# Two-layer cross-attention network with feed-forward and gated experts on Trainium

A Trainium2 kernel in raw Bass, and a series of changes to it. Each change is traced through the code, then its result is given.

The kernel is written in raw engine blocks: sync issues the loads and stores, gpsimd splits weights into high and low fp16 halves, and the tensor, scalar and vector engines share the arithmetic. Layer 0 normalises and transposes 16 token tiles of 128 rows, runs 32 cross-attention steps (8 head groups by 4 chunks), and then a feed-forward part with a small expert path, chunk by chunk. Layer 1 runs `attn` once per tile, and the dense experts of tile `n - 1` are interleaved with the attention of tile `n`. The token tiles stay in `X`; matmul and transpose results pass through eight PSUM banks that are reused throughout. Only counting semaphores such as `n_turned`, `u_lo` and `a_qhi` order the engines, and most waits compute their count from the tile, step or chunk index.

## The inputs

The reference program's inputs, by name, type and shape:

~~~text
x: float32 [32, 64, 512]
ctx_4096: float32 [32, 64, 512]
L0_xattn_Wq: float32 [512, 4096]
L0_xattn_bq: float32 [4096]
L0_xattn_Wkv: float32 [512, 2048]
L0_xattn_bkv: float32 [2048]
L0_xattn_Wo: float32 [4096, 512]
L0_xattn_bo: float32 [512]
L0_ffn_gate_w: float32 [512, 8]
L0_ffn_up_w: float32 [512, 1024]
L0_ffn_down_w: float32 [1024, 512]
L0_ffn_fc1_w: float32 [512, 256]
L0_ffn_fc2_w: float32 [256, 512]
L0_ffn_expert_w: float32 [256, 256]
L0_ffn_ln_gamma: float32 [512]
L0_ffn_ln_beta: float32 [512]
L1_xattn_wq: float32 [512, 512]
L1_xattn_wk: float32 [128, 512]
L1_xattn_wv: float32 [128, 512]
L1_xattn_wo: float32 [512, 512]
L1_xattn_ln_w: float32 [512]
L1_ffn_W_gate: float32 [512, 8]
L1_ffn_b_gate: float32 [8]
L1_ffn_W_e: float32 [8, 512, 512]
L1_ffn_b_e: float32 [8, 512]
~~~

## The kernel

This version passes the check below. Parts that the changes do not touch are left out, as marked.

~~~python
from contextlib import ExitStack
import concourse.bass as bass
from concourse import mybir
F32 = mybir.dt.float32
F16 = mybir.dt.float16
U32 = mybir.dt.uint32
ACT = mybir.ActivationFunctionType
ALU = mybir.AluOpType
AX = mybir.AxisListType
ds = bass.ds
P = 128
D = 512
KC = D // P
NTOK = 32 * 64
NT = NTOK // P
NC = 4
CH = NTOK // NC
TC = CH // P
BC = CH // 64
NG = 8
HG = 4
HD1 = 16
INT = 1024
LAT = 256
NE = 8
EPS = 1e-5
WS = 64.0
UN = 1.0 / WS
UN2 = UN * UN
PS = 64.0
SC0 = UN2 * P ** -0.5
SC1 = UN2 * HD1 ** -0.5
PASSES = ((0, 0), (0, 1), (1, 0))
def w(eng, sem, value):
    if not (isinstance(value, int) and value <= 0):
        eng.wait_ge(sem, value)
def build(nc, x, ctxT, wB, biasB, bo, up, down, small0, fc2, gam, bet, wq1, wkv1, wo1, lnw, we, be, bg, out):
    with ExitStack() as stack:
        def sb(name, cols, dt=F16):
            return stack.enter_context(nc.sbuf_tensor(name, [P, cols], dt))[:, :]
        def sem(name):
            return stack.enter_context(nc.semaphore(name))
        banks = [stack.enter_context(nc.psum_tensor(f"bank{i}", [P, 512], F32))[:, :] for i in range(8)]
        banks16 = [b.bitcast(F16) for b in banks]
        X = sb("X", NT * D, F32).rearrange("p (t d) -> p t d", t=NT)
        CT = sb("CT", NC * 2 * KC * CH).rearrange("p (c s k n) -> p c s k n", c=NC, s=2, k=KC)
# ... lines 47 to 49 left out
        AW = sb("AW", 10240)
# ... lines 51 to 69 left out
        def parts(region, off, k, n):
            return region[:, off:off + 2 * k * n].rearrange("p (s k n) -> p s k n", s=2, k=k)
# ... lines 72 to 74 left out
        XT = R1.rearrange("p (c s k n) -> p c s k n", c=NC, s=2, k=KC)
        GW = 10240
# ... lines 77 to 81 left out
        V = R4[:, 7168:9216].rearrange("p (b s d) -> p b s d", b=BC, s=2)
# ... lines 83 to 98 left out
        TA, TF = parts(R4, 2048, KC, P), parts(R4, 3072, KC, P)
# ... lines 100 to 138 left out
        def alone(eng, sem_, value):
            eng.wait_ge(sem_, value)
            eng.sem_inc(waits_passed, 1)
        block = stack.enter_context(nc.Block())
        def conv_of_group(g, j):
            return 1 + j if isinstance(g, int) and g == 0 else 4 + 3 * g + j
        @block.sync
        def _(sp):
            sp.dma_start(X[:, 0:TC, :], x[0:CH, :].rearrange("(t p) d -> p t d", p=P)).then_inc(x_in, 16)
            def piece(k, src, conv_before):
                w(sp, w_lo, conv_before)
                n = src.shape[1]
                sp.dma_start(raw[:, kp(k), 0:n], src).then_inc(raw_in[kp(k)], 16)
            def kp(k):
                return k[1] if isinstance(k, tuple) else k % 2
            cuts = ((0, 2048), (2048, 3072), (3072, 5120))
            piece(0, ctxT[0], 0)
            piece(1, wB[0, :, 0:2048], 0)
            sp.dma_start(biases, biasB).then_inc(const_in, 16)
            sp.dma_start(lnwT, lnw).then_inc(const_in, 16)
            sp.dma_start(bob, bo.broadcast_to([P, D])).then_inc(const_in, 16)
            sp.dma_start(bgb, bg.broadcast_to([P, NE])).then_inc(const_in, 16)
            piece(2, wB[0, :, 2048:3072], 1)
            for c in range(1, NC):
                sp.dma_start(X[:, c * TC:(c + 1) * TC, :],
                             x[c * CH:(c + 1) * CH, :].rearrange("(t p) d -> p t d", p=P)).then_inc(x_in, 16)
            piece(3, wB[0, :, 3072:5120], 2)
            for c in range(1, NC):
                piece(3 + c, ctxT[c], 2 + c)
            for j, (a, b) in enumerate(cuts):
                piece(7 + j, wB[1, :, a:b], 6 + j)
            with sp.Fori(0, 3) as i:
                for par in range(2):
                    for j, (a, b) in enumerate(cuts):
                        k = 3 * par + j
                        piece((None, k % 2), wB[ds(i * 2 + 2 + par, 1), :, a:b].rearrange("a p n -> (a p) n"),
                              i * 6 + 9 + k)
            sp.wait_ge(bo_added, NT)
            sp.dma_start(gamb, gam.broadcast_to([P, D])).then_inc(gb_in, 16)
            sp.dma_start(betb, bet.broadcast_to([P, D])).then_inc(gb_in, 16)
            piece(28, up[:, 0:2048], 27)
            piece(29, up[:, 2048:4096], 28)
            piece(30, small0, 29)
            piece(31, down[:, 0:2048], 30)
            piece(32, down[:, 2048:4096], 33)
            piece(33, fc2, 34)
            piece(34, wq1, 35)
            piece(35, wkv1, 36)
            piece(36, wo1, 37)
            piece(37, we[0], 39)
            piece(38, we[1], 40)
            for e in range(2, NE):
                piece(37 + e, we[e], 39 + e)
            sp.wait_ge(w_lo, 48)
            sp.dma_start(R3, be.broadcast_to([P, NE * D])).then_inc(be_in, 16)
            with sp.Fori(0, NT) as n:
                sp.wait_ge(x_done, n + 1)
                sp.dma_start(out[ds(n * P, P), :], X[:, ds(n, 1), :].rearrange("p a d -> p (a d)")).then_inc(out_done, 16)
            sp.wait_ge(out_done, 16 * NT)
        @block.gpsimd
        def _(pool):
# ... lines 200 to 224 left out
            def halves(region, off, total, start=0, n=None):
                n = total if n is None else n
                return region[:, off + start:off + start + n], region[:, off + total + start:off + total + start + n]
            def ctx_piece(k, c):
                pool.wait_ge(raw_in[k % 2], 16 * (k // 2 + 1))
                chunk = CT[:, c].rearrange("p s k n -> p s (k n)")
                split(k, raw[:, k % 2, :], chunk[:, 0], chunk[:, 1], 1.0)
            def group_piece(k, slot, arrivals, par, j):
                alone(pool, raw_in[slot], arrivals * 16)
                off, n = ((0, 2048), (4096, 1024), (6144, 2048))[j]
                hi, lo = halves(R2, GW * par + off, n)
                split(k, raw[:, slot, 0:n], hi, lo)
            ctx_piece(0, 0)
            for j in range(3):
                group_piece(1 + j, (1 + j) % 2, (1 + j) // 2 + 1, 0, j)
            for c in range(1, NC):
                ctx_piece(3 + c, c)
            with pool.Fori(0, NT) as n:
                pool.wait_ge(n_xn, n + 1)
                xt = X[:, ds(n, 1), :].rearrange("p a d -> p (a d)")
                g.tensor_tensor(xt, xt, bob, ALU.add).then_inc(bo_added, 1)
            for j in range(3):
                group_piece(7 + j, (7 + j) % 2, (7 + j) // 2 + 1, 1, j)
            with pool.Fori(0, 3) as i:
                for par in range(2):
                    pool.wait_ge(y_mm, i * 32 + 16 * (par + 1))
# ... lines 251 to 253 left out
            def landed(k):
                pool.wait_ge(raw_in[k % 2], 16 * (k // 2 + 1))
# ... lines 256 to 276 left out
            for e in range(NE):
# ... lines 278 to 280 left out
                split(40 + e, raw[:, (37 + e) % 2, :], *halves(R1 if e < 4 else R2, 4096 * (e % 4), 2048))
            pool.wait_ge(f_add, NT)
            pool.wait_ge(w_lo, 48)
            g.memset(V1[64:P, :, 1, :], 0.0).then_inc(z_ready, 1)
# ... lines 285 to 287 left out
            def k_copy(n):
                alone(pool, a_klo, n + 1)
                g.tensor_copy(ks[:, :, 1, 0:3, :], ks[:, :, 0, 0:3, :]).then_inc(a_kdup, 1)
            def add_experts(n):
# ... lines 292 to 296 left out
                pool.wait_ge(e_acc, n * (NE - 1) + NE - 1)
                xt = X[:, ds(n, 1), :].rearrange("p a d -> p (a d)")
                g.tensor_tensor(xt, xt, acc, ALU.add).then_inc(x_done, 1)
            k_copy(0)
            with pool.Fori(0, NT - 1) as n:
                k_copy(n + 1)
                add_experts(n)
            add_experts(NT - 1)
        def norm_stats(dve, n, par, xt, rms=False):
            s = stat[:, 16 * par:16 * par + 16]
            nc.vector.bn_stats(s[:, 0:6], xt).then_inc(n_bn, 1)
            alone(dve, n_bn, n + 1)
            nc.vector.bn_aggr(s[:, 6:8], s[:, 0:6]).then_inc(n_mv, 1)
            dve.wait_ge(n_mv, n + 1)
            nc.vector.tensor_scalar(s[:, 8:9], s[:, 7:8], 1.0 + EPS if rms else 1.0, EPS * EPS if rms else EPS,
                                    ALU.mult, ALU.add).then_inc(n_arg, 1)
        def norm_root(act, n, par):
            s = stat[:, 16 * par:16 * par + 16]
            act.wait_ge(n_arg, n + 1)
            nc.scalar.activation(s[:, 9:10], s[:, 8:9], ACT.Ln).then_inc(n_ln, 1)
            act.wait_ge(n_ln, n + 1)
            nc.scalar.activation(s[:, 10:11], s[:, 9:10], ACT.Exp, scale=-0.5).then_inc(n_r0, 1)
        def newton(dve, s, n, sem_r0, sem_a, sem_b, sem_r):
            dve.wait_ge(sem_r0, n + 1)
            nc.vector.scalar_tensor_tensor(out=s[:, 11:12], in0=s[:, 8:9], scalar=s[:, 10:11], in1=s[:, 10:11],
                                           op0=ALU.mult, op1=ALU.mult).then_inc(sem_a, 1)
            dve.wait_ge(sem_a, n + 1)
            nc.vector.tensor_scalar(s[:, 12:13], s[:, 11:12], -0.5, 1.5, ALU.mult, ALU.add).then_inc(sem_b, 1)
            dve.wait_ge(sem_b, n + 1)
            nc.vector.tensor_tensor(s[:, 13:14], s[:, 10:11], s[:, 12:13], ALU.mult).then_inc(sem_r, 1)
            dve.wait_ge(sem_r, n + 1)
        def norm_apply(dve, n, par, xt):
            s = stat[:, 16 * par:16 * par + 16]
            newton(dve, s, n, n_r0, n_a, n_b, n_r)
            nc.vector.tensor_scalar(xn, xt, s[:, 6:7], s[:, 13:14], ALU.subtract, ALU.mult).then_inc(n_xn, 1)
            dve.wait_ge(n_hi, n + 1)
            w(dve, n_turned, n - 1)
            nc.vector.tensor_tensor(xs[:, par, 1, :], xn, xs[:, par, 0, :], ALU.subtract).then_inc(n_lo, 1)
        def norm_hi(act, n, par):
            act.wait_ge(n_xn, n + 1)
            w(act, n_turned, n - 1)
            nc.scalar.activation(xs[:, par, 0, :], xn, ACT.Copy).then_inc(n_hi, 1)
        def norm_turn(pe, n, par, bank):
            pe.wait_ge(n_lo, n + 1)
            w(pe, n_stored, n)
            for sk in range(2 * KC):
                last = pe.transpose(banks16[bank][:, sk * P:(sk + 1) * P],
                                    xs[:, par, sk // KC, (sk % KC) * P:(sk % KC + 1) * P], ident)
            last.then_inc(n_turned, 1)
        def norm_store(act, n, bank, dst):
            act.wait_ge(n_turned, n + 1)
            nc.scalar.activation(dst, banks16[bank][:, 0:2 * KC * P].rearrange("p (a n) -> p a n", a=2 * KC),
                                 ACT.Copy).then_inc(n_stored, 1)
        def x_tile(n):
            return X[:, n, :] if isinstance(n, int) else X[:, ds(n, 1), :].rearrange("p a d -> p (a d)")
        @block.tensor
        def _(pe):
            pe.wait_ge(id_ready, 1)
            for par in range(2):
                norm_turn(pe, par, par, 4 + par)
            with pe.Fori(1, NT // 2) as i:
                for par in range(2):
                    norm_turn(pe, i * 2 + par, par, 4 + par)
            def group3(dst, pairs, incs):
                m = len(pairs) * len(PASSES)
                k = 0
                for a, b in pairs:
                    for sa, sb_ in PASSES:
                        last = pe.matmul(dst, a(sa), b(sb_), start=(k == 0), stop=(k == m - 1))
                        k += 1
                if incs is not None:
                    last.then_inc(incs, 1)
                return last
            def b_proj(s, c, par, j):
                n = s * 6 + j
                w(pe, p_lo, n - 1)
                if j < 5:
                    W_ = WBq[par] if j < 4 else WBkv[par]
                    src = XT if j < 4 else CT
                    cols = slice(j * P, (j + 1) * P) if j < 4 else slice(0, P)
                    group3(banks[j % 2], [(lambda p, k=k: W_[:, p, k, cols], lambda p, k=k: src[:, c, p, k, :])
# ... lines 378 to 384 left out
            def b_scores(s, hf):
                for blk in range(8):
                    b, hp = 4 * hf + blk // 2, blk % 2
                    last = group3(banks[2 + hf][:, blk * 64:(blk + 1) * 64],
                                  [(lambda p: qT[:, p, b, 2 * hp:2 * hp + 2, :].rearrange("p h l -> p (h l)"),
                                    lambda p: kT[:, p, b * 64:(b + 1) * 64])], None)
                last.then_inc(s_mm, 1)
            def b_turn(s, hf):
                pe.wait_ge(s_plo, s * 2 + hf + 1)
                for blk in range(8):
                    last = pe.transpose(banks16[4 + hf][:, blk * P:(blk + 1) * P],
                                        PPb[:, 8 * hf + blk].rearrange("p s m -> p (s m)"), ident)
                last.then_inc(t_mm, 1)
            def b_pv(s, jb):
# ... lines 399 to 410 left out
            def b_out(s, par, t):
                pe.wait_ge(o_lo, s * 4 + t + 1)
                if t >= 2:
                    pe.wait_ge(y_add, s * 4 + t - 1)
                group3(banks[4 + t % 2], [(lambda p, h=h: oT[:, p, h, t * P:(t + 1) * P],
                                           lambda p, h=h: WBo[par][:, p, h, :]) for h in range(HG)], y_mm)
            def b_step(s, c, par, last):
                pe.wait_ge(p_lo, s * 6 + 5)
                b_scores(s, 0)
                b_scores(s, 1)
                nxt = (s + 1, (c + 1) % NC, par if c < NC - 1 else 1 - par)
                def proj(j):
                    if not last:
                        b_proj(*nxt, j)
                if not last and c == NC - 1:
                    pe.wait_ge(w_lo, group_ready(s))
                for j in range(3):
# ... lines 428 to 439 left out
            def group_ready(s):
                if isinstance(s, int):
                    return conv_of_group((s + 1) // NC, 2) + 1
                i, k = s_parts[0], s_parts[1]
                return i * 6 + (4 + 3 * ((k + 1) // NC) + 3)
            s_parts = [None, None]
            pe.wait_ge(n_stored, TC)
# ... lines 447 to 452 left out
            pe.wait_ge(w_lo, 7)
            with pe.Fori(0, 3) as i:
                for k in range(8):
                    s_parts[0], s_parts[1] = i, k
                    b_step(i * 8 + k, k % NC, k // NC, False)
            for s in range(24, 32):
                b_step(s, s % NC, (s // NC) % 2, s == 31)
            pe.wait_ge(w_lo, 36)
            pe.wait_ge(y_add, 128)
            pe.wait_ge(p_lo, 192)
            with pe.Fori(0, NC) as c:
                for t in range(TC):
                    norm_turn(pe, c * TC + (NT + t), t % 2, 4 + t % 2)
                pe.wait_ge(n_stored, c * TC + (NT + TC))
                for j in range(12):
                    if j >= 2:
                        pe.wait_ge(u_lo, c * 12 + j - 1)
                    dst = banks[j % 2]
                    if j < 8:
                        group3(dst, [(lambda p, k=k: Wup[:, p, k, j * P:(j + 1) * P], lambda p, k=k: T1[:, p, k, :])
                                     for k in range(KC)], u_mm)
                    elif j < 10:
                        m = j - 8
                        group3(dst, [(lambda p, k=k: Wfc1[:, p, k, m * P:(m + 1) * P], lambda p, k=k: T1[:, p, k, :])
                                     for k in range(KC)], u_mm)
                    else:
                        m = j - 10
                        if m == 0:
                            for t in range(TC):
# ... lines 482 to 484 left out
                            last.then_inc(g_mm, 1)
                            pe.wait_ge(u_lo, c * 12 + 10)
                        group3(dst, [(lambda p, k=k: Wex[:, p, k, m * P:(m + 1) * P], lambda p, k=k: xlT[:, p, k, :])
                                     for k in range(2)], u_mm)
                for t in range(TC):
# ... lines 490 to 495 left out
                    if t == 0:
                        pe.wait_ge(u_lo, c * 12 + 12)
                    group3(banks[bf], [(lambda p, k=k: eoT[:, p, k, tt], lambda p, k=k: Wfc2[:, p, k, :])
                                       for k in range(2)], f_mm)
            def attn(n, par, ffn, nxt):
# ... lines 501 to 505 left out
                def expert(*es):
                    if ffn is not None:
                        for e in es:
                            experts(n - 1, e)
                if ffn is not None:
                    norm_turn(pe, ffn, 0, 7)
                    gate(n - 1, ffn)
                expert(0)
# ... lines 514 to 519 left out
                pe.wait_ge(a_kdup, n + 1)
                for g in range(NG):
                    last = pe.transpose(banks16[6][:, g * P:(g + 1) * P], ks[:, g].rearrange("p j s d -> p (j s d)"), ident)
                last.then_inc(a_tk, 1)
                expert(1)
                def scores(b):
# ... lines 526 to 530 left out
                    else:
                        pe.wait_ge(b_sub, n * 2 + 1)
                    for blk in range(16):
                        j, g = blk % 2, blk // 2
                        rows = slice(64 * j, 64 * j + 48)
                        last = pe.matmul(banks[j][:, g * 64:(g + 1) * 64],
# ... lines 537 to 539 left out
                def turn(b):
                    pe.wait_ge(b_plo, n * 2 + b + 1)
                    if b == 1:
                        pe.wait_ge(b_tev, n * 2 + 1)
                    for blk in range(16):
                        last = pe.transpose(banks16[4 + blk // 8][:, (blk % 8) * P:(blk % 8 + 1) * P],
                                            PP1[:, blk].rearrange("p s m -> p (s m)"), ident)
                    last.then_inc(b_t, 1)
                def pv(b):
                    pe.wait_ge(b_tev, n * 2 + b + 1)
                    if b == 1:
                        pe.wait_ge(b_on, n * 2 + 1)
                    for blk in range(16):
                        g = blk % NG
                        for p in range(2):
                            last = pe.matmul(banks[6][:, blk * 16:(blk + 1) * 16], PT1[:, blk * P:(blk + 1) * P],
                                             V1[:, b, p, g * 16:(g + 1) * 16], start=(p == 0), stop=(p == 1))
                    last.then_inc(b_o, 1)
                scores(0)
                expert(2)
                scores(1)
                expert(3)
                turn(0)
                expert(4)
                pv(0)
                turn(1)
# ... lines 566 to 579 left out
                if nxt is not None:
                    norm_turn(pe, nxt, 1, 7)
            def attn_norm(n):
                return 33 if isinstance(n, int) and n == 0 else n * 2 + 32
            def ctx_tile(n):
                if isinstance(n, int):
                    return lambda p, k: CT[:, n // TC, p, k, (n % TC) * P:(n % TC + 1) * P]
                return ct_of[0]
            ct_of = [None]
            def gate(n, norm):
                pe.wait_ge(n_stored, norm + 1)
                pe.wait_ge(a_klo, n + 2) if attn_running[0] else None
                pe.wait_ge(a_kvhi, n + 2) if attn_running[0] else None
                group3(banks[1][:, 256:256 + NE], [(lambda p, k=k: TF[:, p, k, :], lambda p, k=k: Wg1[:, p, k, :])
                                                   for k in range(KC)], r_mm)
            attn_running = [True]
            def experts(n, e):
                if not (isinstance(n, int) and n == 0 and e < 2):
                    pe.wait_ge(e_bias, n * NE + e - 1 if e > 0 else n * NE)
                group3(banks[2 + e % 2], [(lambda p, k=k: TF[:, p, k, :], lambda p, k=k: We[e][:, p, k, :])
                                          for k in range(KC)], e_mm)
            pe.wait_ge(f_add, NT)
            pe.wait_ge(w_lo, 40)
            pe.wait_ge(z_ready, 4)
            norm_turn(pe, 32, 0, 7)
            attn(0, 0, None, 33)
            pe.wait_ge(w_lo, 48)
            attn(1, 1, 34, 35)
            with pe.Fori(0, 3) as i:
                for k in range(2, 6):
                    n = i * 4 + k
                    ch = k // TC
                    ct_of[0] = lambda p, kc, ch=ch, k=k: CT[:, ds(i + ch, 1), p, kc, (k % TC) * P:(k % TC + 1) * P]\
                        .rearrange("p a n -> p (a n)")
                    attn(n, k % 2, n * 2 + 32, n * 2 + 33)
            for n in range(14, NT):
                attn(n, n % 2, n * 2 + 32, n * 2 + 33 if n < NT - 1 else None)
            attn_running[0] = False
            norm_turn(pe, 63, 1, 7)
            gate(NT - 1, 63)
            for e in range(NE):
                experts(NT - 1, e)
        @block.scalar
        def _(act):
            sc = nc.scalar
            act.wait_ge(x_in, 16 * NC)
            def turn_x(n, t, dst):
                norm_root(act, n, t % 2)
                norm_hi(act, n, t % 2)
                norm_store(act, n, 4 + t % 2, dst)
            for t in range(TC):
                turn_x(t, t, XT[:, 0, :, :, t * P:(t + 1) * P].rearrange("p s k n -> p (s k) n"))
            with act.Fori(1, NC) as c:
                for t in range(TC):
                    turn_x(c * TC + t, t, XT[:, ds(c, 1), :, :, t * P:(t + 1) * P].rearrange("p a s k n -> p (a s k) n"))
            def bias_col(g, a):
                return biases[:, ds(g + a, 1)] if not isinstance(g, int) else biases[:, g + a:g + a + 1]
            def proj_hi(s, g, j):
                alone(act, p_mm, s * 6 + j + 1)
                if j < 4:
                    sc.activation(qT[:, 0, :, j, :], banks[j % 2].rearrange("p (b l) -> p b l", l=64), ACT.Identity, bias=bias_col(g * HG, j)).then_inc(p_hi, 1)
                elif j == 4:
                    sc.activation(kT[:, 0, :], banks[0], ACT.Identity, bias=bias_col(g, 32)).then_inc(p_hi, 1)
                else:
                    v = banks[1].rearrange("p (t d) -> p t d", t=TC)
                    for odd in range(2):
                        for half in range(2):
                            last = sc.activation(V[64 * half:64 * half + 64, odd:BC:2, 0, :],
                                                 v[64 * odd:64 * odd + 64], ACT.Copy, scale=UN)
                    last.then_inc(p_hi, 1)
            def o_part(s, g, jb):
                alone(act, o_mm, s * 4 + jb + 1)
                sc.activation(oT[:, 0, :, jb * P:(jb + 1) * P], banks[6 + jb % 2].rearrange("p (h n) -> p h n", h=HG), ACT.Identity,
                              bias=bias_col(g, 40)).then_inc(o_hi, 1)
            def b_step(s, g, gn, last):
                def proj(j):
                    if not last:
                        proj_hi(s + 1, gn, j)
                def exp(hf):
                    act.wait_ge(s_sub, s * 2 + hf + 1)
                    e = Eb[:, 8 * hf:8 * hf + 8, :]
                    sc.activation(e, e, ACT.Exp, scale=SC0).then_inc(s_exp, 1)
                def phi(hf):
                    act.wait_ge(s_prob, s * 2 + hf + 1)
                    sc.activation(PPb[:, 8 * hf:8 * hf + 8, 0, :], Eb[:, 8 * hf:8 * hf + 8, :], ACT.Copy).then_inc(s_phi, 1)
                def turned(hf):
                    act.wait_ge(t_mm, s * 2 + hf + 1)
                    sc.activation(PTb[:, hf * 1024:(hf + 1) * 1024], banks16[4 + hf], ACT.Copy).then_inc(t_ev, 1)
# ... lines 668 to 684 left out
            for j in range(6):
                proj_hi(0, 0, j)
            with act.Fori(0, 3) as i:
                for k in range(8):
                    b_step(i * 8 + k, i * 2 + k // NC, i * 2 + (k + 1) // NC, False)
            for s in range(24, 32):
                b_step(s, s // NC, (s + 1) // NC, s == 31)
            with act.Fori(0, NC) as c:
                for t in range(TC):
                    n = c * TC + (NT + t)
                    norm_root(act, n, t % 2)
                    norm_hi(act, n, t % 2)
                    norm_store(act, n, 4 + t % 2, T1[:, :, :, t * P:(t + 1) * P].rearrange("p s k n -> p (s k) n"))
                for j in range(12):
                    m = c * 12 + j
# ... lines 700 to 704 left out
                    else:
                        dst = (xlT if j < 10 else eoT)[:, 0, j % 2, :]
                        sc.activation(dst, banks[j % 2], ACT.Copy, scale=UN).then_inc(u_hi, 1)
                for t in range(TC):
                    s = ystat
# ... lines 710 to 713 left out
                    sc.activation(s[:, 10:11], s[:, 9:10], ACT.Exp, scale=-0.5).then_inc(y_r0, 1)
            def norm(idx, par, dst):
                norm_root(act, idx, par)
                norm_hi(act, idx, par)
                norm_store(act, idx, 7, dst.rearrange("p s k n -> p (s k) n"))
            def expert(n, e):
                act.wait_ge(e_bias, n * NE + e + 1)
                if e == 0:
                    act.wait_ge(r_mask, n + 1)
                    w(act, x_done, n)
                dst = acc if e == 0 else tmp[:, e % 2, :]
                sc.activation(dst, tmp[:, e % 2, :], ACT.Relu, scale=msk[:, 16 + e:17 + e]).then_inc(e_rel, 1)
            def attn(n, ffn, nxt):
                act.wait_ge(a_q, n + 1)
                q = banks[0].rearrange("p (h d) -> p h d", h=32)
                sc.activation(qs[:, :, 0, :], q, ACT.Copy)
                sc.activation(qs[:, :, 2, :], q, ACT.Copy).then_inc(a_qhi, 1)
                act.wait_ge(a_kv, n + 1)
                k = banks[1][:, 0:P].rearrange("p (g d) -> p g d", g=NG)
                sc.activation(ks[:, :, 0, 0, :], k, ACT.Copy)
                sc.activation(ks[:, :, 0, 1, :], k, ACT.Copy)
# ... lines 735 to 741 left out
                def ex(*es):
                    if ffn is not None:
                        for e in es:
                            expert(n - 1, e)
# ... lines 746 to 783 left out
                for b in range(2):
                    last = sc.activation(oT1[:, :, :, b * 64:(b + 1) * 64],
                                         banks16[7][:, b * 512:(b + 1) * 512].rearrange("p (s u l) -> p s u l", s=4, u=2),
                                         ACT.Copy)
                last.then_inc(a_toev, 1)
                ex(7)
                if nxt is not None:
                    norm(nxt, 1, TA)
            act.wait_ge(f_add, NT)
            norm(32, 0, TA)
            act.wait_ge(z_ready, 4)
            attn(0, None, 33)
            attn(1, 34, 35)
            with act.Fori(0, 6) as i:
                for k in range(2, 4):
                    n = i * 2 + k
                    attn(n, n * 2 + 32, n * 2 + 33)
            attn(NT - 2, 2 * (NT - 2) + 32, 2 * (NT - 2) + 33)
            attn(NT - 1, 2 * (NT - 1) + 32, None)
            norm(63, 1, TF)
            for e in range(NE):
                expert(NT - 1, e)
        @block.vector
        def _(dve):
            v = nc.vector
            dve.wait_ge(x_in, 16 * NC)
            def turn_x(n, par):
                norm_stats(dve, n, par, x_tile(n))
                norm_apply(dve, n, par, x_tile(n))
            for par in range(2):
                turn_x(par, par)
            with dve.Fori(1, NT // 2) as i:
                for par in range(2):
                    turn_x(i * 2 + par, par)
            def bias_col(g, a):
                return biases[:, ds(g + a, 1)] if not isinstance(g, int) else biases[:, g + a:g + a + 1]
            def lo(dst, src, bias, hi, done):
                v.scalar_tensor_tensor(out=dst, in0=src, scalar=bias, in1=hi, op0=ALU.add, op1=ALU.subtract).then_inc(done, 1)
            def proj_lo(s, g, j):
                dve.wait_ge(p_hi, s * 6 + j + 1)
                if j < 4:
                    lo(qT[:, 1, :, j, :], banks[j % 2].rearrange("p (b l) -> p b l", l=64), bias_col(g * HG, j), qT[:, 0, :, j, :], p_lo)
                elif j == 4:
                    lo(kT[:, 1, :], banks[0], bias_col(g, 32), kT[:, 0, :], p_lo)
                else:
                    vv = banks[1].rearrange("p (t d) -> p t d", t=TC)
# ... lines 830 to 834 left out
            def b_step(s, g, gn, last):
                def proj(j):
                    if not last:
                        proj_lo(s + 1, gn, j)
                def blocks(hf):
                    return slice(8 * hf, 8 * hf + 8)
                def wide(cols):
                    return cols.unsqueeze(2).to_broadcast([P, 8, 64])
                def shift(hf):
                    n = s * 2 + hf + 1
                    S = banks[2 + hf].rearrange("p (k m) -> p k m", m=64)
                    dve.wait_ge(s_mm, n)
                    v.tensor_reduce(smx[:, blocks(hf)], S, AX.X, ALU.max).then_inc(s_max, 1)
                    dve.wait_ge(s_max, n)
                    v.tensor_tensor(Eb[:, blocks(hf), :], S, wide(smx[:, blocks(hf)]), ALU.subtract).then_inc(s_sub, 1)
# ... lines 850 to 859 left out
                def plo(hf):
                    dve.wait_ge(s_phi, s * 2 + hf + 1)
                    v.tensor_tensor(PPb[:, blocks(hf), 1, :], Eb[:, blocks(hf), :], PPb[:, blocks(hf), 0, :],
                                    ALU.subtract).then_inc(s_plo, 1)
                def olo(jb):
                    dve.wait_ge(o_hi, s * 4 + jb + 1)
                    cols = slice(jb * P, (jb + 1) * P)
                    lo(oT[:, 1, :, cols], banks[6 + jb % 2].rearrange("p (h n) -> p h n", h=HG), bias_col(g, 40),
                       oT[:, 0, :, cols], o_lo)
# ... lines 869 to 884 left out
                for t in range(TC):
                    dve.wait_ge(y_mm, s * 4 + t + 1)
                    xt = x_tile(((s if isinstance(s, int) else s_k[0]) % NC) * TC + t)
                    v.scalar_tensor_tensor(out=xt, in0=banks[4 + t % 2], scalar=UN2, in1=xt,
                                           op0=ALU.mult, op1=ALU.add).then_inc(y_add, 1)
            s_k = [0]
            for j in range(6):
                proj_lo(0, 0, j)
            dve.wait_ge(bo_added, NT)
            with dve.Fori(0, 3) as i:
                for k in range(8):
                    s_k[0] = k
                    b_step(i * 8 + k, i * 2 + k // NC, i * 2 + (k + 1) // NC, False)
            for s in range(24, 32):
                b_step(s, s // NC, (s + 1) // NC, s == 31)
            dve.wait_ge(y_add, 128)
            dve.wait_ge(gb_in, 32)
            with dve.Fori(0, NC) as c:
                for t in range(TC):
                    n = c * TC + (NT + t)
                    norm_stats(dve, n, t % 2, x_tile(c * TC + t))
                    norm_apply(dve, n, t % 2, x_tile(c * TC + t))
                for j in range(12):
                    if j == 10:
                        alone(dve, g_mm, c + 1)
                        for t in range(TC):
                            last = v.max(m8[:, t * NE:(t + 1) * NE], banks[5][:, t * NE:(t + 1) * NE])
                        last.then_inc(g_top, 1)
                        dve.wait_ge(g_top, c + 1)
                        for t in range(TC):
                            last = v.tensor_scalar(rsum[:, t:t + 1], m8[:, t * NE:t * NE + 1],
                                                   m8[:, t * NE + 1:t * NE + 2], UN2, ALU.add, ALU.mult)
                        last.then_inc(g_sum, 1)
                    if j < 8:
                        dve.wait_ge(u_rel, c * 8 + j + 1)
                        if j > 0:
                            dve.wait_ge(u_lo, c * 12 + j)
                        v.tensor_tensor(h32, rel[:, j % 2, :], rel[:, j % 2, :], ALU.mult).then_inc(u_sq, 1)
                        dve.wait_ge(u_hi, c * 12 + j + 1)
                        v.tensor_tensor(hT[:, 1, j, :], h32, hT[:, 0, j, :], ALU.subtract).then_inc(u_lo, 1)
                    else:
                        dst = xlT if j < 10 else eoT
                        dve.wait_ge(u_hi, c * 12 + j + 1)
                        v.scalar_tensor_tensor(out=dst[:, 1, j % 2, :], in0=banks[j % 2], scalar=UN,
                                               in1=dst[:, 0, j % 2, :], op0=ALU.mult, op1=ALU.subtract).then_inc(u_lo, 1)
                dve.wait_ge(g_sum, c + 1)
                for t in range(TC):
                    n = c * TC + t
                    bd, bf = (6, 7) if t % 2 == 0 else (2, 3)
                    xt = x_tile(n)
                    s = ystat
                    y = xn
# ... lines 937 to 952 left out
                    dve.wait_ge(f_b, n + 1)
                    v.tensor_tensor(xt, xt, y, ALU.add).then_inc(f_add, 1)
            def mask_of(n):
                dve.wait_ge(r_mm, n + 1)
                v.scalar_tensor_tensor(out=lgt, in0=banks[1][:, 256:256 + NE], scalar=UN, in1=bgb,
                                       op0=ALU.mult, op1=ALU.add).then_inc(r_lg, 1)
                alone(dve, r_lg, n + 1)
                v.max(m8[:, 0:8], lgt).then_inc(r_top, 1)
                alone(dve, r_top, n + 1)
                v.max_index(idx8, m8[:, 0:8], lgt).then_inc(r_idx, 1)
# ... lines 963 to 981 left out
            def norm(idx, par, n, rms):
                norm_stats(dve, idx, par, x_tile(n), rms)
                norm_apply(dve, idx, par, x_tile(n))
            def attn(n, ffn, nxt):
                dve.wait_ge(a_qhi, n + 1)
                v.tensor_tensor(qs[:, :, 1, :], banks[0].rearrange("p (h d) -> p h d", h=32), qs[:, :, 0, :],
                                ALU.subtract).then_inc(a_qlo, 1)
                dve.wait_ge(a_kvhi, n + 1)
                v.tensor_tensor(ks[:, :, 0, 2, :], banks[1][:, 0:P].rearrange("p (g d) -> p g d", g=NG),
                                ks[:, :, 0, 0, :], ALU.subtract)
                for b in range(2):
                    h = slice(64 * b, 64 * b + 64)
                    last = v.scalar_tensor_tensor(out=V1[0:64, b, 1, :], in0=banks[1][h, P:2 * P], scalar=UN,
                                                  in1=V1[h, b, 0, :], op0=ALU.mult, op1=ALU.subtract)
                last.then_inc(a_klo, 1)
                if ffn is not None:
                    norm(ffn, 0, n - 1, False)
                    mask_of(n - 1)
                def ex(*es):
                    if ffn is not None:
                        for e in es:
                            expert(n - 1, e)
                ex(0, 1)
                def wide(cols, k):
                    return cols.unsqueeze(2).to_broadcast([P, cols.shape[1], k])
                for b in range(2):
                    m = n * 2 + b + 1
                    dve.wait_ge(b_s, m)
                    for h in range(2):
                        last = v.tensor_reduce(smx[:, 8 * h:8 * h + 8], banks[h].rearrange("p (k m) -> p k m", m=64), AX.X, ALU.max)
                    last.then_inc(b_max, 1)
                    dve.wait_ge(b_max, m)
                    for h in range(2):
                        last = v.tensor_tensor(E1[:, 8 * h:8 * h + 8, :], banks[h].rearrange("p (k m) -> p k m", m=64),
                                               wide(smx[:, 8 * h:8 * h + 8], 64), ALU.subtract)
                    last.then_inc(b_sub, 1)
                    if b == 0:
                        ex(2)
                    dve.wait_ge(b_exp, m)
                    v.tensor_reduce(smx[:, 16:32], E1, AX.X, ALU.add).then_inc(b_sum, 1)
                    dve.wait_ge(b_sum, m)
                    if b == 1:
                        on(n, 0)
                    v.reciprocal(smx[:, 32:48], smx[:, 16:32]).then_inc(b_rec, 1)
                    dve.wait_ge(b_phi, m)
                    v.scalar_tensor_tensor(out=PP1[:, :, 1, :], in0=E1, scalar=PS, in1=PP1[:, :, 0, :],
                                           op0=ALU.mult, op1=ALU.subtract).then_inc(b_plo, 1)
                    if b == 0:
                        ex(3)
                ex(4, 5)
                on(n, 1)
                ex(6, 7)
                dve.wait_ge(a_y, n + 1)
                xt = x_tile(n)
                v.scalar_tensor_tensor(out=xt, in0=banks[0], scalar=UN2, in1=xt, op0=ALU.mult, op1=ALU.add).then_inc(a_add, 1)
                if nxt is not None:
                    norm(nxt, 1, n + 1, True)
            def on(n, b):
                m = n * 2 + b + 1
                dve.wait_ge(b_o, m)
                dve.wait_ge(b_rec, m)
                v.tensor_tensor(on32.rearrange("p (k d) -> p k d", d=16), banks[6][:, 0:256].rearrange("p (k d) -> p k d", d=16),
                                smx[:, 32:48].unsqueeze(2).to_broadcast([P, 16, 16]), ALU.mult).then_inc(b_on, 1)
                dve.wait_ge(b_ohi, m)
                v.tensor_tensor(onh[:, b, 1, :], on32, onh[:, b, 0, :], ALU.subtract).then_inc(b_olo, 1)
            dve.wait_ge(f_add, NT)
            norm(32, 0, 0, True)
            attn(0, None, 33)
            dve.wait_ge(be_in, 16)
            attn(1, 34, 35)
            with dve.Fori(0, 6) as i:
                for k in range(2, 4):
                    n = i * 2 + k
                    attn(n, n * 2 + 32, n * 2 + 33)
            attn(NT - 2, 2 * (NT - 2) + 32, 2 * (NT - 2) + 33)
            attn(NT - 1, 2 * (NT - 1) + 32, None)
            dve.wait_ge(a_add, NT)
            norm(63, 1, NT - 1, False)
            mask_of(NT - 1)
            for e in range(NE):
                expert(NT - 1, e)
def kernel(**inputs):
    import numpy as np
    import concourse.bacc as bacc
    from concourse.bass_utils import run_bass_kernel_spmd
    a = {k: np.asarray(v) for k, v in inputs.items()}
    def rows(m, k):
        return m.reshape(k, P, m.shape[1]).transpose(1, 0, 2).reshape(P, -1)
    ctx = a["ctx_4096"].reshape(NTOK, D)
    ctxT = np.stack([rows(ctx[c * CH:(c + 1) * CH].T, KC) for c in range(NC)])
    Wq, Wkv, Wo = a["L0_xattn_Wq"], a["L0_xattn_Wkv"], a["L0_xattn_Wo"]
    wB = np.stack([np.concatenate([
        rows(Wq[:, g * 512:(g + 1) * 512], KC),
        rows(np.concatenate([Wkv[:, g * P:(g + 1) * P], Wkv[:, 1024 + g * P:1024 + (g + 1) * P]], 1), KC),
        rows(Wo[g * 512:(g + 1) * 512], HG)], 1) for g in range(NG)])
    biasB = np.concatenate([a["L0_xattn_bq"].reshape(32, P).T, a["L0_xattn_bkv"].reshape(16, P).T], 1)
    wo1 = a["L1_xattn_wo"].T.reshape(NG, 2, 2, HD1, D)
    wo1 = wo1.transpose(0, 3, 2, 1, 4).reshape(P, 4 * D)
    arrays = {
# ... lines 1081 to 1096 left out
    args = [nc.dram_tensor(k, v.shape, mybir.dt.from_np(v.dtype), kind="ExternalInput").ap() for k, v in arrays.items()]
    args.append(nc.dram_tensor("out_0", (NTOK, D), F32, kind="ExternalOutput").ap())
# ... lines 1099 to 1102 left out
~~~

## The check

Each version is built for the chip and then run in the instruction-level simulator with its race detector on. The run must end, and the outputs must be finite and agree with the reference within bounds. A version can fail by a data race (a PSUM bank conflict among them), a semaphore race, a deadlock, NaN or inf, wrong values, a read of memory that it has not written, or a refusal by the build. The simulator fills memory that was never written with NaN and refuses most reads of bytes that still belong to an earlier tile.

## Change 1, to the kernel above

~~~diff
--- before.py
+++ after.py
@@ -465,8 +465,7 @@
                     norm_turn(pe, c * TC + (NT + t), t % 2, 4 + t % 2)
                 pe.wait_ge(n_stored, c * TC + (NT + TC))
                 for j in range(12):
-                    if j >= 2:
-                        pe.wait_ge(u_lo, c * 12 + j - 1)
+                    pe.wait_ge(u_lo, c * 12 + max(j - 1, 0))
                     dst = banks[j % 2]
                     if j < 8:
                         group3(dst, [(lambda p, k=k: Wup[:, p, k, j * P:(j + 1) * P], lambda p, k=k: T1[:, p, k, :])
~~~

In the feed-forward loop of the tensor block, the wait on `u_lo` before each group now runs for every `j`, with the count `c * 12 + max(j - 1, 0)`. Two things are to be checked: whether every `u_lo` count waited for is reached without the matmuls behind that wait, and whether the last readers of `banks[j % 2]` have finished before `group3` overwrites it, across chunks too.

The vector loop adds to `u_lo` once for each of the twelve `j` of a chunk, so a chunk adds 12. For `j >= 2` the line still asks for `c * 12 + j - 1`, which covers groups 0 to `j - 2`, all issued earlier by the tensor engine. For `j` of 0 and 1 it asks for `c * 12`. That is 0 in the first chunk. In a later chunk it is the count already awaited at `t == 0` of the chunk before, by `pe.wait_ge(u_lo, c * 12 + 12)`. No count depends on a matmul behind its own wait.

Group `j` overwrites the bank of group `j - 2`, and for `j >= 2` the count that guards it is unchanged. Groups 0 and 1 overwrite what groups 10 and 11 of the previous chunk left. Those are read by the scalar engine up to `u_hi`, then by the vector instruction with `in0=banks[j % 2]`, which itself increments `u_lo`. With all `c * 12` counted, both readers are done. In the first chunk `pe.wait_ge(p_lo, 192)` stands ahead of the loop, and 32 steps of 6 projections make 192.

Verdict: it passes the check.

Result: the version passed the check.

## Change 2, on top of change 1

~~~diff
--- before.py
+++ after.py
@@ -325,16 +325,16 @@
             dve.wait_ge(sem_b, n + 1)
             nc.vector.tensor_tensor(s[:, 13:14], s[:, 10:11], s[:, 12:13], ALU.mult).then_inc(sem_r, 1)
             dve.wait_ge(sem_r, n + 1)
-        def norm_apply(dve, n, par, xt):
+        def norm_apply(dve, n, par, xt, lag=1):
             s = stat[:, 16 * par:16 * par + 16]
             newton(dve, s, n, n_r0, n_a, n_b, n_r)
             nc.vector.tensor_scalar(xn, xt, s[:, 6:7], s[:, 13:14], ALU.subtract, ALU.mult).then_inc(n_xn, 1)
             dve.wait_ge(n_hi, n + 1)
-            w(dve, n_turned, n - 1)
+            w(dve, n_turned, n - lag)
             nc.vector.tensor_tensor(xs[:, par, 1, :], xn, xs[:, par, 0, :], ALU.subtract).then_inc(n_lo, 1)
-        def norm_hi(act, n, par):
+        def norm_hi(act, n, par, lag=1):
             act.wait_ge(n_xn, n + 1)
-            w(act, n_turned, n - 1)
+            w(act, n_turned, n - lag)
             nc.scalar.activation(xs[:, par, 0, :], xn, ACT.Copy).then_inc(n_hi, 1)
         def norm_turn(pe, n, par, bank):
             pe.wait_ge(n_lo, n + 1)
@@ -352,9 +352,7 @@
         @block.tensor
         def _(pe):
             pe.wait_ge(id_ready, 1)
-            for par in range(2):
-                norm_turn(pe, par, par, 4 + par)
-            with pe.Fori(1, NT // 2) as i:
+            with pe.Fori(0, NT // 2) as i:
                 for par in range(2):
                     norm_turn(pe, i * 2 + par, par, 4 + par)
             def group3(dst, pairs, incs):
@@ -549,7 +547,7 @@
                     if b == 1:
                         pe.wait_ge(b_on, n * 2 + 1)
                     for blk in range(16):
-                        g = blk % NG
+                        g = blk // 2
                         for p in range(2):
                             last = pe.matmul(banks[6][:, blk * 16:(blk + 1) * 16], PT1[:, blk * P:(blk + 1) * P],
                                              V1[:, b, p, g * 16:(g + 1) * 16], start=(p == 0), stop=(p == 1))
@@ -603,15 +601,14 @@
             norm_turn(pe, 32, 0, 7)
             attn(0, 0, None, 33)
             pe.wait_ge(w_lo, 48)
-            attn(1, 1, 34, 35)
             with pe.Fori(0, 3) as i:
-                for k in range(2, 6):
+                for k in range(1, 5):
                     n = i * 4 + k
                     ch = k // TC
                     ct_of[0] = lambda p, kc, ch=ch, k=k: CT[:, ds(i + ch, 1), p, kc, (k % TC) * P:(k % TC + 1) * P]\
                         .rearrange("p a n -> p (a n)")
                     attn(n, k % 2, n * 2 + 32, n * 2 + 33)
-            for n in range(14, NT):
+            for n in range(13, NT):
                 attn(n, n % 2, n * 2 + 32, n * 2 + 33 if n < NT - 1 else None)
             attn_running[0] = False
             norm_turn(pe, 63, 1, 7)
@@ -622,15 +619,12 @@
         def _(act):
             sc = nc.scalar
             act.wait_ge(x_in, 16 * NC)
-            def turn_x(n, t, dst):
-                norm_root(act, n, t % 2)
-                norm_hi(act, n, t % 2)
-                norm_store(act, n, 4 + t % 2, dst)
-            for t in range(TC):
-                turn_x(t, t, XT[:, 0, :, :, t * P:(t + 1) * P].rearrange("p s k n -> p (s k) n"))
-            with act.Fori(1, NC) as c:
+            with act.Fori(0, NT // TC) as c:
                 for t in range(TC):
-                    turn_x(c * TC + t, t, XT[:, ds(c, 1), :, :, t * P:(t + 1) * P].rearrange("p a s k n -> p (a s k) n"))
+                    n = c * TC + t
+                    norm_root(act, n, t % 2)
+                    norm_hi(act, n, t % 2, min(t, 1))
+                    norm_store(act, n, 4 + t % 2, XT[:, ds(c, 1), :, :, t * P:(t + 1) * P].rearrange("p a s k n -> p (a s k) n"))
             def bias_col(g, a):
                 return biases[:, ds(g + a, 1)] if not isinstance(g, int) else biases[:, g + a:g + a + 1]
             def proj_hi(s, g, j):
@@ -792,12 +786,10 @@
             norm(32, 0, TA)
             act.wait_ge(z_ready, 4)
             attn(0, None, 33)
-            attn(1, 34, 35)
-            with act.Fori(0, 6) as i:
-                for k in range(2, 4):
+            with act.Fori(0, 7) as i:
+                for k in range(1, 3):
                     n = i * 2 + k
                     attn(n, n * 2 + 32, n * 2 + 33)
-            attn(NT - 2, 2 * (NT - 2) + 32, 2 * (NT - 2) + 33)
             attn(NT - 1, 2 * (NT - 1) + 32, None)
             norm(63, 1, TF)
             for e in range(NE):
@@ -806,14 +798,10 @@
         def _(dve):
             v = nc.vector
             dve.wait_ge(x_in, 16 * NC)
-            def turn_x(n, par):
-                norm_stats(dve, n, par, x_tile(n))
-                norm_apply(dve, n, par, x_tile(n))
-            for par in range(2):
-                turn_x(par, par)
-            with dve.Fori(1, NT // 2) as i:
+            with dve.Fori(0, NT // 2) as i:
                 for par in range(2):
-                    turn_x(i * 2 + par, par)
+                    norm_stats(dve, i * 2 + par, par, x_tile(i * 2 + par))
+                    norm_apply(dve, i * 2 + par, par, x_tile(i * 2 + par), par)
             def bias_col(g, a):
                 return biases[:, ds(g + a, 1)] if not isinstance(g, int) else biases[:, g + a:g + a + 1]
             def lo(dst, src, bias, hi, done):
@@ -901,6 +889,7 @@
             with dve.Fori(0, NC) as c:
                 for t in range(TC):
                     n = c * TC + (NT + t)
+                    w(dve, f_add, c * TC)
                     norm_stats(dve, n, t % 2, x_tile(c * TC + t))
                     norm_apply(dve, n, t % 2, x_tile(c * TC + t))
                 for j in range(12):
@@ -1047,12 +1036,10 @@
             norm(32, 0, 0, True)
             attn(0, None, 33)
             dve.wait_ge(be_in, 16)
-            attn(1, 34, 35)
-            with dve.Fori(0, 6) as i:
-                for k in range(2, 4):
+            with dve.Fori(0, 7) as i:
+                for k in range(1, 3):
                     n = i * 2 + k
                     attn(n, n * 2 + 32, n * 2 + 33)
-            attn(NT - 2, 2 * (NT - 2) + 32, 2 * (NT - 2) + 33)
             attn(NT - 1, 2 * (NT - 1) + 32, None)
             dve.wait_ge(a_add, NT)
             norm(63, 1, NT - 1, False)
~~~

The change folds peeled first and last tiles into loops on three engines, gives the `n_turned` waits a `lag`, adds an `f_add` wait, and computes `g` in `pv` as `blk // 2`. Two things are to be checked: whether the `n_turned` waits with `lag` protect `xs` and can always be met, and whether `g` selects the `V1` columns of the head group held in that block of `PT1`.

In the vector loop `lag` is `par`, so tile `n = i * 2 + par` waits for `n_turned` of `2i`: `n` in half 0, `n - 1` in half 1. The scalar loop passes `min(t, 1)`, giving `n` at `t` of 0 and `n - 1` otherwise. The same half of `xs` last held tile `n - 2`, whose turn is increment `n - 1`. A count of `n` needs only the turn of tile `n - 1`, fed by `n_hi`, `n_lo` and `n_stored` of earlier tiles. `xs` is protected and every wait can be met.

In `scores`, `j, g = blk % 2, blk // 2` sends group `g` to `banks[j]` at column `g * 64`. The vector engine moves bank `h` into `E1[:, 8 * h:8 * h + 8, :]`, so `E1` block `8j + g` holds group `g`. `PP1` keeps that order, and `on` scales block `k` of `banks[6]` by the reciprocal sum of `E1` block `k`.

Block `blk` in `pv` therefore belongs to group `blk % 8`, but `g = blk // 2` picks the `V1` columns. Block 1 takes group 0, block 8 takes group 4; only blocks 0 and 15 agree. Fourteen of sixteen blocks weight another group's values, and the instruction that increments `a_add` carries finite, wrong sums into `X`.

Verdict: it gives wrong values.

Result: the version gave wrong values.

~~~text
output 0 (32, 64, 512): relative error 1.372e-01 (under 2e-2 is asked for); farthest at (30, 4, 67): 1.4787633419036865 for 4.112536430358887
~~~

## Change 3, to the kernel above

~~~diff
--- before.py
+++ after.py
@@ -352,9 +352,7 @@
         @block.tensor
         def _(pe):
             pe.wait_ge(id_ready, 1)
-            for par in range(2):
-                norm_turn(pe, par, par, 4 + par)
-            with pe.Fori(1, NT // 2) as i:
+            with pe.Fori(0, NT // 2) as i:
                 for par in range(2):
                     norm_turn(pe, i * 2 + par, par, 4 + par)
             def group3(dst, pairs, incs):
~~~

The tensor block's first two `norm_turn` calls move into the loop, which now starts at 0 instead of 1. Two things are to be checked: whether the waits on `n_lo` and `n_stored` ask for reachable counts when the tile index is a loop expression equal to 0 or 1, and whether the loop turns each of the `NT` tiles once, with the `xs` half and bank the other engines use.

Inside the loop `n` is not a Python integer, so `w(pe, n_stored, n)` emits a wait for every tile. For tile 0 it asks for 0, which holds from the start, and `n_lo` of 1 comes from the vector engine's own tile 0. For tile 1 it asks for `n_stored` of 1. The scalar engine's `norm_store` gives that after `n_turned` reaches 1, the increment on tile 0's last transpose, which the tensor engine has already issued. `n_lo` of 2 needs `n_hi` of 2, which needs no turn beyond tile 0's. Both tiles' waits can be met.

Eight trips of two give `i * 2 + par`, tiles 0 to 15, each once. The vector engine writes `xs[:, par]` for the same `n` and `par`. The scalar engine uses `t % 2` with `n` equal to `c * TC + t`; `TC` is 4, so `t % 2` is `n % 2`, and it reads bank `4 + t % 2`. `n_lo` follows the vector engine's wait on `n_hi`, so both parts of the half are written before the transposes. `n_stored` of `n` shows that tile `n - 2` has left the bank. The halves agree on all three engines, and the banks on the two that use them.

Verdict: it passes the check.

Result: the version passed the check.

## Change 4, on top of change 1

~~~diff
--- before.py
+++ after.py
@@ -603,9 +603,8 @@
             norm_turn(pe, 32, 0, 7)
             attn(0, 0, None, 33)
             pe.wait_ge(w_lo, 48)
-            attn(1, 1, 34, 35)
             with pe.Fori(0, 3) as i:
-                for k in range(2, 6):
+                for k in range(1, 5):
                     n = i * 4 + k
                     ch = k // TC
                     ct_of[0] = lambda p, kc, ch=ch, k=k: CT[:, ds(i + ch, 1), p, kc, (k % TC) * P:(k % TC + 1) * P]\
~~~

In the tensor block, the separate `attn(1, 1, 34, 35)` is removed and the loop after it runs `k` from 1 to 4 instead of 2 to 5. Two things are to be checked: whether `ct_of` selects the chunk and columns of `CT` that belong to tile `n`, and whether the loop and the unrolled calls around it run `attn` once for every tile that the scalar and vector engines process.

With `k` from 1 to 4, `n = i * 4 + k` covers tiles 1 to 12. `ch = k // TC` is 0 for 1 to 3 and 1 for 4, so `i + ch` equals `n // 4`, and `k % TC` equals `n % 4`. `ct_of` selects the right part of `CT`.

Around the loop the tensor engine runs `attn(0, 0, None, 33)` and then `range(14, NT)`, so tile 13 has no call. The scalar and vector loops still end with 13. After tile 12, norms 0 to 57 are turned and stored, and `n_turned` and `n_stored` stand at 58.

In tile 13 the scalar engine waits for `a_q` of 14, the vector engine for `a_qhi` of 14 from the copy behind it, gpsimd for `a_klo` of 14, and sync for `x_done`. The tensor engine is in tile 14, where `attn_norm(14)` is 60 and `norm_turn(pe, ffn, 0, 7)`, with `ffn` 60, also needs `n_stored` of 60. The two missing counts are the scalar engine's stores of norms 58 and 59. The first needs `n_turned` of 59, and the tensor engine's next turn lies behind that very wait. Nobody can move.

Verdict: it deadlocks.

Result: the version deadlocked.

~~~text
DeadlockException: Deadlock detected!
simulate(): machine quiescent with 53 timeline(s) still parked — deadlock:
  core 0 I-12275: parked on SemWait { wait: SyncWait { sync_type: semaphore, id: 170, ant_name: Some("a_qhi"), wait_mode: sem_ge_reg, wait_value: None, wait_reg: Some("DVE_tmp_12272") }, receive_overhead_ns: 7 }
  core 0 I-12277: parked on DeviceAcquire { device: Engine { engine: DVE, component: WAIT_STAGE }, role: OTHER, parts: DeviceParts { mask: 65535, mode: 0 } }
  core 0 I-12278: parked on DeviceAcquire { device: Engine { engine: DVE, component: WAIT_STAGE }, role: OTHER, parts: DeviceParts { mask: 65535, mode: 0 } }
  core 0 I-12279: parked on DeviceAcquire { device: Engine { engine: DVE, component: WAIT_STAGE }, role: OTHER, parts: DeviceParts { mask: 65535, mode: 0 } }
[cut]
~~~
